# Attention phase 2: new slots, across the 32-head loop, for the next block's input work and the previous block's output work on TensorE, ScalarE and VectorE

A Trainium2 kernel in raw Bass, reviewed for correctness before it was run.

## The reference

~~~python
import numpy as np
import jax
import jax.numpy as jnp
def _softmax(x, axis=-1):
    return jax.nn.softmax(x, axis=axis)
def _gelu(x):
    return jax.nn.gelu(x, approximate=True)
def _silu(x):
    return jax.nn.silu(x)
def _sigmoid(x):
    return jax.nn.sigmoid(x)
def _layernorm(x, axis=-1, eps=1e-05):
    m = jnp.mean(x, axis=axis, keepdims=True)
    v = jnp.var(x, axis=axis, keepdims=True)
    return (x - m) / jnp.sqrt(v + eps)
def _scatter_add(tgt, idx, src, axis=0):
    return tgt.at[idx].add(src)
def _segment_sum(src, seg, n):
    return jax.ops.segment_sum(src, seg, n)
kernel_name = 'mk_seq_postln_d2_jaxref_r8_0e98e3'
def setup_inputs(seed: int=0):
    np.random.seed(seed)
    _w = jnp.asarray
    def _L0_attn_setup():
        import jax, jax.numpy as jnp
        import numpy as np
        B, N, E, H = (1, 512, 256, 16)
        D = E // H
        DEGREE = 4
        LN_EPS = 1e-05
        ROPE_BASE = 10000.0
        def rope_cos_sin(n, d):
            inv_freq = 1.0 / ROPE_BASE ** (jnp.arange(0, d, 2, dtype=jnp.float32) / d)
            t = jnp.arange(n, dtype=jnp.float32)[:, None] * inv_freq[None, :]
            return (jnp.cos(t), jnp.sin(t))
        def apply_rope(x, cos, sin):
            x1, x2 = jnp.split(x, 2, axis=-1)
            c = cos[None, :, None, :]
            s = sin[None, :, None, :]
            return jnp.concatenate([x1 * c - x2 * s, x1 * s + x2 * c], axis=-1)
        def layernorm(x, scale, bias, eps=LN_EPS):
            m = jnp.mean(x, axis=-1, keepdims=True)
            v = jnp.var(x, axis=-1, keepdims=True)
            return (x - m) * jax.lax.rsqrt(v + eps) * scale + bias
        def polynomial_attention(q, k, v, degree, is_causal):
            a = jnp.einsum('bhnd,bhmd->bhnm', q, k) ** degree
            if is_causal:
                a = jnp.tril(a)
            denom = jnp.sum(a, axis=-1, keepdims=True)
            return jnp.einsum('bhnm,bhmd->bhnd', a / denom, v)
        key = jax.random.key(seed)
        k0, k1, k2 = jax.random.split(key, 3)
        x = jax.random.normal(k0, (B, N, E), dtype=jnp.float32)
        w_qkv = jax.random.normal(k1, (E, 3 * E), dtype=jnp.float32) * (1.0 / np.sqrt(E))
        w_out = jax.random.normal(k2, (E, E), dtype=jnp.float32) * (1.0 / np.sqrt(E))
        ln_scale = jnp.ones((D,), dtype=jnp.float32)
        ln_bias = jnp.zeros((D,), dtype=jnp.float32)
        return {'x': x, 'w_qkv': w_qkv, 'w_out': w_out, 'ln_scale': ln_scale, 'ln_bias': ln_bias}
    _L0_attn_in = _L0_attn_setup()
    def _L0_ffn_setup():
        import jax, jax.numpy as jnp
        import numpy as np
        DIM_IN = 256
        DIM_HIDDEN = 1024
        key = jax.random.key(seed)
        k_x, k_g, k_u, k_d = jax.random.split(key, 4)
        s_in = 1.0 / np.sqrt(DIM_IN)
        s_hid = 1.0 / np.sqrt(DIM_HIDDEN)
        x = jax.random.normal(k_x, (4, 256, DIM_IN), dtype=jnp.float32)
        w_gate = jax.random.uniform(k_g, (DIM_HIDDEN, DIM_IN), jnp.float32, -s_in, s_in)
        w_up = jax.random.uniform(k_u, (DIM_HIDDEN, DIM_IN), jnp.float32, -s_in, s_in)
        w_down = jax.random.uniform(k_d, (DIM_IN, DIM_HIDDEN), jnp.float32, -s_hid, s_hid)
        return {'x': x, 'w_gate': w_gate, 'w_up': w_up, 'w_down': w_down}
    _L0_ffn_in = _L0_ffn_setup()
    def _L1_attn_setup():
        import jax, jax.numpy as jnp
        import numpy as np
        HIDDEN = 256
        HEADS = 32
        HEAD_DIM = HIDDEN // HEADS
        MAX_POS = 64
        TABLE = 2 * MAX_POS - 1
        def _rel_bias(rel_pos, seq_len):
            pos = jnp.arange(seq_len)
            rel = pos[None, :] - pos[:, None] + (MAX_POS - 1)
            rel = jnp.clip(rel, 0, TABLE - 1)
            return rel_pos[rel].mean(axis=-1)
        key = jax.random.key(seed)
        k = jax.random.split(key, 6)
        B, S = (16, 64)
        return {'hidden_states': jax.random.normal(k[0], (B, S, HIDDEN), dtype=jnp.float32), 'wq': jax.random.normal(k[1], (HIDDEN, HIDDEN), dtype=jnp.float32) * 0.02, 'wk': jax.random.normal(k[2], (HIDDEN, HIDDEN), dtype=jnp.float32) * 0.02, 'wv': jax.random.normal(k[3], (HIDDEN, HIDDEN), dtype=jnp.float32) * 0.02, 'wo': jax.random.normal(k[4], (HIDDEN, HIDDEN), dtype=jnp.float32) * 0.02, 'rel_pos': jax.random.normal(k[5], (TABLE, HEAD_DIM), dtype=jnp.float32)}
    _L1_attn_in = _L1_attn_setup()
    def _L1_ffn_setup():
        import jax, jax.numpy as jnp
        import numpy as np
        E = 8
        TOP_K = 2
        H = 256
        I = 176
        SI = 704
        key = jax.random.key(seed)
        ks = jax.random.split(key, 9)
        s = lambda fan_in: 1.0 / np.sqrt(fan_in)
        return {'hidden_states': jax.random.normal(ks[0], (4, 256, H), dtype=jnp.float32), 'router_w': jax.random.normal(ks[1], (E, H), dtype=jnp.float32) * s(H), 'w_gate': jax.random.normal(ks[2], (E, H, I), dtype=jnp.float32) * s(H), 'w_up': jax.random.normal(ks[3], (E, H, I), dtype=jnp.float32) * s(H), 'w_down': jax.random.normal(ks[4], (E, I, H), dtype=jnp.float32) * s(I), 'sw_gate': jax.random.normal(ks[5], (H, SI), dtype=jnp.float32) * s(H), 'sw_up': jax.random.normal(ks[6], (H, SI), dtype=jnp.float32) * s(H), 'sw_down': jax.random.normal(ks[7], (SI, H), dtype=jnp.float32) * s(SI), 'shared_gate_w': jax.random.normal(ks[8], (H,), dtype=jnp.float32) * s(H)}
    _L1_ffn_in = _L1_ffn_setup()
    _d = {'L0_attn_x': _L0_attn_in['x'], 'L0_attn_w_qkv': _L0_attn_in['w_qkv'], 'L0_attn_w_out': _L0_attn_in['w_out'], 'L0_attn_ln_scale': _L0_attn_in['ln_scale'], 'L0_attn_ln_bias': _L0_attn_in['ln_bias'], 'L0_ffn_w_gate': _L0_ffn_in['w_gate'], 'L0_ffn_w_up': _L0_ffn_in['w_up'], 'L0_ffn_w_down': _L0_ffn_in['w_down'], 'L1_attn_wq': _L1_attn_in['wq'], 'L1_attn_wk': _L1_attn_in['wk'], 'L1_attn_wv': _L1_attn_in['wv'], 'L1_attn_wo': _L1_attn_in['wo'], 'L1_attn_rel_pos': _L1_attn_in['rel_pos'], 'L1_ffn_router_w': _L1_ffn_in['router_w'], 'L1_ffn_w_gate': _L1_ffn_in['w_gate'], 'L1_ffn_w_up': _L1_ffn_in['w_up'], 'L1_ffn_w_down': _L1_ffn_in['w_down'], 'L1_ffn_sw_gate': _L1_ffn_in['sw_gate'], 'L1_ffn_sw_up': _L1_ffn_in['sw_up'], 'L1_ffn_sw_down': _L1_ffn_in['sw_down'], 'L1_ffn_shared_gate_w': _L1_ffn_in['shared_gate_w']}
    _x0 = _d['L0_attn_x']
    _d['L0_attn_x'] = jax.random.normal(jax.random.fold_in(jax.random.key(seed), 1), (8, 256, 256), dtype=_x0.dtype)
    del _x0
    return _d
def reference(L0_attn_x, L0_attn_w_qkv, L0_attn_w_out, L0_attn_ln_scale, L0_attn_ln_bias, L0_ffn_w_gate, L0_ffn_w_up, L0_ffn_w_down, L1_attn_wq, L1_attn_wk, L1_attn_wv, L1_attn_wo, L1_attn_rel_pos, L1_ffn_router_w, L1_ffn_w_gate, L1_ffn_w_up, L1_ffn_w_down, L1_ffn_sw_gate, L1_ffn_sw_up, L1_ffn_sw_down, L1_ffn_shared_gate_w):
    def _L0_attn_ref(x, w_qkv, w_out, ln_scale, ln_bias):
        import jax, jax.numpy as jnp
        import numpy as np
        B, N, E, H = (1, 512, 256, 16)
        D = E // H
        DEGREE = 4
        LN_EPS = 1e-05
        ROPE_BASE = 10000.0
        def rope_cos_sin(n, d):
            inv_freq = 1.0 / ROPE_BASE ** (jnp.arange(0, d, 2, dtype=jnp.float32) / d)
            t = jnp.arange(n, dtype=jnp.float32)[:, None] * inv_freq[None, :]
            return (jnp.cos(t), jnp.sin(t))
        def apply_rope(x, cos, sin):
            x1, x2 = jnp.split(x, 2, axis=-1)
            c = cos[None, :, None, :]
            s = sin[None, :, None, :]
            return jnp.concatenate([x1 * c - x2 * s, x1 * s + x2 * c], axis=-1)
        def layernorm(x, scale, bias, eps=LN_EPS):
            m = jnp.mean(x, axis=-1, keepdims=True)
            v = jnp.var(x, axis=-1, keepdims=True)
            return (x - m) * jax.lax.rsqrt(v + eps) * scale + bias
        def polynomial_attention(q, k, v, degree, is_causal):
            a = jnp.einsum('bhnd,bhmd->bhnm', q, k) ** degree
            if is_causal:
                a = jnp.tril(a)
            denom = jnp.sum(a, axis=-1, keepdims=True)
            return jnp.einsum('bhnm,bhmd->bhnd', a / denom, v)
        b, n, e = x.shape
        proj = x @ w_qkv
        q, k, v = jnp.split(proj, 3, axis=-1)
        q = q.reshape(b, n, H, D)
        k = k.reshape(b, n, H, D)
        v = v.reshape(b, n, H, D)
        cos, sin = rope_cos_sin(n, D)
        q = apply_rope(q, cos, sin)
        k = apply_rope(k, cos, sin)
        q = q.transpose(0, 2, 1, 3)
        k = k.transpose(0, 2, 1, 3)
        v = v.transpose(0, 2, 1, 3)
        q = layernorm(q, ln_scale, ln_bias)
        k = layernorm(k, ln_scale, ln_bias)
        out = polynomial_attention(q, k, v, DEGREE, True)
        out = out.transpose(0, 2, 1, 3).reshape(b, n, e)
        out = out @ w_out
        return out
    def _L0_ffn_ref(x, w_gate, w_up, w_down):
        import jax, jax.numpy as jnp
        import numpy as np
        DIM_IN = 256
        DIM_HIDDEN = 1024
        gate = jnp.einsum('bsd,hd->bsh', x, w_gate)
        up = jnp.einsum('bsd,hd->bsh', x, w_up)
        gated = jax.nn.silu(gate) * up
        return jnp.einsum('bsh,dh->bsd', gated, w_down)
    def _L1_attn_ref(hidden_states, wq, wk, wv, wo, rel_pos):
        import jax, jax.numpy as jnp
        import numpy as np
        HIDDEN = 256
        HEADS = 32
        HEAD_DIM = HIDDEN // HEADS
        MAX_POS = 64
        TABLE = 2 * MAX_POS - 1
        def _rel_bias(rel_pos, seq_len):
            pos = jnp.arange(seq_len)
            rel = pos[None, :] - pos[:, None] + (MAX_POS - 1)
            rel = jnp.clip(rel, 0, TABLE - 1)
            return rel_pos[rel].mean(axis=-1)
        B, S, _ = hidden_states.shape
        scale = jnp.sqrt(jnp.float32(HEAD_DIM))
        q = (hidden_states @ wq.T).reshape(B, S, HEADS, HEAD_DIM).transpose(0, 2, 1, 3)
        k = (hidden_states @ wk.T).reshape(B, S, HEADS, HEAD_DIM).transpose(0, 2, 1, 3)
        v = (hidden_states @ wv.T).reshape(B, S, HEADS, HEAD_DIM).transpose(0, 2, 1, 3)
        scores = jnp.einsum('bhqd,bhkd->bhqk', q, k) / scale
        scores = scores + _rel_bias(rel_pos, S)[None, None]
        attn = jax.nn.softmax(scores, axis=-1)
        ctx = jnp.einsum('bhqk,bhkd->bhqd', attn, v)
        ctx = ctx.transpose(0, 2, 1, 3).reshape(B, S, HIDDEN)
        return ctx @ wo.T
    def _L1_ffn_ref(hidden_states, router_w, w_gate, w_up, w_down, sw_gate, sw_up, sw_down, shared_gate_w):
        import jax, jax.numpy as jnp
        import numpy as np
        E = 8
        TOP_K = 2
        H = 256
        I = 176
        SI = 704
        B, S, Hd = hidden_states.shape
        x = hidden_states.reshape(-1, Hd)
        shared = jnp.einsum('ts,sh->th', jax.nn.silu(x @ sw_gate) * (x @ sw_up), sw_down)
        logits = x @ router_w.T
        probs = jax.nn.softmax(logits.astype(jnp.float32), axis=-1)
        top_w, top_i = jax.lax.top_k(probs, TOP_K)
        top_w = top_w / jnp.sum(top_w, axis=-1, keepdims=True)
        combine = jnp.sum(jax.nn.one_hot(top_i, E, dtype=x.dtype) * top_w[..., None].astype(x.dtype), axis=1)
        h = jax.nn.silu(jnp.einsum('th,ehi->eti', x, w_gate)) * jnp.einsum('th,ehi->eti', x, w_up)
        expert_out = jnp.einsum('eti,eih->eth', h, w_down)
        routed = jnp.einsum('eth,te->th', expert_out, combine)
        shared_out = jax.nn.sigmoid(x @ shared_gate_w)[:, None] * shared
        return (routed + shared_out).reshape(B, S, Hd)
    x = L0_attn_x
    x = _layernorm(x + _L0_attn_ref(x, L0_attn_w_qkv, L0_attn_w_out, L0_attn_ln_scale, L0_attn_ln_bias), axis=-1)
    x = _layernorm(x + _L0_ffn_ref(x, L0_ffn_w_gate, L0_ffn_w_up, L0_ffn_w_down), axis=-1)
    x = _layernorm(x + _L1_attn_ref(x, L1_attn_wq, L1_attn_wk, L1_attn_wv, L1_attn_wo, L1_attn_rel_pos), axis=-1)
    x = _layernorm(x + _L1_ffn_ref(x, L1_ffn_router_w, L1_ffn_w_gate, L1_ffn_w_up, L1_ffn_w_down, L1_ffn_sw_gate, L1_ffn_sw_up, L1_ffn_sw_down, L1_ffn_shared_gate_w), axis=-1)
    return x
_drawn_inputs = setup_inputs
def setup_inputs(seed=0):
    import zlib
    import numpy as np
    out = dict(_drawn_inputs(seed))
    spreads = {'L0_attn_ln_scale': (1.0, 0.2), 'L0_attn_ln_bias': (0.0, 0.1)}
    factors = {'L1_attn_wq': 8.0, 'L1_attn_wk': 8.0, 'L1_attn_rel_pos': 8.0}
    for name, (base, spread) in spreads.items():
        noise = np.random.default_rng([zlib.crc32(name.encode()), seed]).standard_normal(out[name].shape)
        drawn = base * np.exp(spread * noise) if base else spread * noise
        out[name] = jnp.asarray(drawn.astype(out[name].dtype))
    for name, factor in factors.items():
        out[name] = (out[name] * factor).astype(out[name].dtype)
    return out
~~~

## The kernel before

This version passed the check below.

Parts that the change does not touch are left out, as marked.

~~~python
from contextlib import ExitStack
import concourse.bass as bass
from concourse import mybir
ALU = mybir.AluOpType
ACT = mybir.ActivationFunctionType
F32 = mybir.dt.float32
F32R = mybir.dt.float32r
AX_X = mybir.AxisListType.X
P = 128
T = 2048
E = 256
S = 256
KT = E // P
EPS = 1e-5
ROWS = 2 * S
NBANK = 8
FMIN = -3.0e38
H0, D0 = 16, 16
H2, D2 = 32, 8
MAXPOS = 64
TABLE = 2 * MAXPOS - 1
F1 = 1024
NEXP, IE, SI = 8, 176, 704
TILES1 = F1 // P
TILES3 = -(-(NEXP * IE + SI) // P)
UNIT = 2 * KT * P + E
GATES = NEXP + 1
QSCALE = -float(D2) ** -0.5
def program(nc, x, rope, ln, aw0, wu1, aw2, rel, wu3, router, sel, out):
    with ExitStack() as ctx:
        def sem(name):
            return ctx.enter_context(nc.semaphore(name))
        def sb(name, width, dt=F32):
            return ctx.enter_context(nc.sbuf_tensor(name, [P, width], dt))
# ... lines 35 to 46 left out
        x1 = nc.dram_tensor("x1", [T, E], F32, kind="Internal").ap()
        x2 = nc.dram_tensor("x2", [T, E], F32, kind="Internal").ap()
        x3 = nc.dram_tensor("x3", [T, E], F32, kind="Internal").ap()
        ediag = nc.dram_tensor("ediag", [1, ROWS], F32, kind="Internal").ap()
        with nc.sbuf_tensor("before", [P, (TILES3 - 3) * 2 * UNIT], F32), nc.sbuf_tensor(
                "ring", [P, 4 * UNIT], F32) as ring:
            pass
        WU = ctx.enter_context(nc.sbuf_tensor("WU", [P, TILES3, 2, UNIT], F32R))
        AW = ctx.enter_context(nc.sbuf_tensor("AW", [P, 2, KT, 1024], F32R))
        RT = sb("RT", 9216, F32R)
        G = sb("G", 11392)
# ... lines 58 to 65 left out
        ps = ctx.enter_context(nc.psum_tensor("ps", [P, NBANK, 512], F32))
# ... lines 67 to 70 left out
        OT = G[:, 2560:4608]
        VP = G[:, 4608:5248]
        WORK = G[:, 5248:11392]
        QT = cut(RT, 0, [8, S])
        KTT = cut(RT, 2048, [8, S])
        QS = RT[:, 4096:6144]
        KS = RT[:, 6144:8192]
# ... lines 78 to 91 left out
        HT = {f: cut(v, 2048, [3, 2, 512]) for f, v in hidden.items()}
# ... lines 93 to 123 left out
        SELW = AW[0:2 * GATES].rearrange("p a b c -> p (a b c)")[:, 0:TILES3 * P]
        CWT = AW[0:2 * GATES].rearrange("p a b c -> p (a b c)")[:, TILES3 * P:TILES3 * P + 512]
        ROT, SQ, CEN = (WORK[:, 3072 + 1024 * n:4096 + 1024 * n] for n in range(3))
        ROT2 = SQ
        VS = G[:, 512:1024]
        def v_and_one(f):
            return VP.rearrange("p (t c) -> p t c", t=2)
        B_XT, B_QT, B_KT = 6, 7, 6
        B_V = {0: 7, 2: 6}
        B_QK = {0: (4, 7), 2: (6, 6)}
        B_CT = {0: 5, 2: 7}
        B_Y = {0: 5, 2: 7}
        C_BANKS = {0: (5, 6), 2: (7, 7, 7, 7)}
        LAST_CT, LAST_Y, LAST_C = 0, 1, (0, 1, 0, 1)
# ... lines 138 to 188 left out
        PIECES = 4
        PARTS = {0: 0, 1: PIECES * TILES1, 2: PIECES * TILES1 + iterations[1]}
        LOADS = {0: 0, 1: TILES1, 2: TILES1 + iterations[1]}
        IN_STEPS = 13
        ROUTE_STEPS = 10
        OUT_STEPS = {0: 4, 1: 3, 2: 6, 3: 3}
# ... lines 195 to 218 left out
        def _(sp):
# ... lines 220 to 225 left out
            for f in range(4):
# ... lines 227 to 238 left out
                if f == 0:
                    sp.dma_start(small[0:TABLE, 0:D2], rel).then_inc(rel_loaded, 16)
                    sp.wait_ge(diag_ready, 1)
                    sp.dma_start(ediag, diagonals).then_inc(diag_stored, 16)
# ... lines 243 to 282 left out
                for i in (range(n - 2, n) if nt == 2 else range(n - 1, n)):
                    weights(i)
                    if i == n - 1 and f < 3:
                        sp.wait_ge(xt_turned[f], turns * n)
                        sp.wait_ge(stored[f], 16 * 2 if f == 1 else 16 * 3)
                        if nt == 2:
                            sp.wait_ge(vp_ready[f], n)
# ... lines 290 to 302 left out
        def _(pe):
# ... lines 304 to 307 left out
            def x_turn(f, b):
# ... lines 309 to 313 left out
                m.then_inc(xt_turned[f], 1)
            def qk(f, b, t, halves=range(KT)):
                tok = slice(P * t, P * (t + 1))
                for k in halves:
# ... lines 318 to 329 left out
            def heads_out(f, b, n):
                pe.wait_ge(heads_q[f], 4 * b + n)
                pe.wait_ge(heads_k[f], 4 * b + n)
            def heads(f, b, n, which=range(2)):
                for src, bank, out in [((QS, B_QT, heads_q[f]), (KS, B_KT, heads_k[f]))[w] for w in which]:
                    w = src.bitcast(F32).rearrange("p (t g c) -> p t g c", t=2, g=8)
# ... lines 336 to 341 left out
                    m.then_inc(heads_turned[f], 1)
            def c_turn(f, b, n, groups, last=False):
                if n == 0:
                    pe.wait_ge(o_copied[f], groups // 2 * (b + 1))
# ... lines 346 to 352 left out
                m.then_inc(c_turned[f], 1)
            def ct_turn(f, b, last=False):
                pe.wait_ge(ctx_done[f], len(C_BANKS[f]) * (b + 1))
                for k in range(KT):
# ... lines 357 to 359 left out
                m.then_inc(ct_turned[f], 1)
            def project(f, b, last=False, tiles=range(2)):
                pe.wait_ge(ct_ready[f], b + 1)
                for t in tiles:
# ... lines 364 to 370 left out
            def phase0():
# ... lines 372 to 385 left out
                def mix(i, quad, first, left):
# ... lines 387 to 394 left out
                    for kt in range(2):
                        for j in range(4):
# ... lines 397 to 399 left out
                            m = pe.matmul(ps[32 * j:32 * j + 32, 4 + quad // 2, cols], vp[:, kt, at:at + 32],
                                          pv[:, 0:S] if kt == 0 else pv[:, S:S + P],
                                          start=kt == 0, stop=kt == 1, skip_group_check=True,
                                          tile_position=(0, 32 * j))
                    m.then_inc(mixed0, 1)
                def one(i, first, left):
                    for p in range(H0 // 2):
                        scores(i, p, first)
                        if p % 2 and (p > 1 or not first):
                            mix(i if p > 1 else i - 1, (p // 2 - 1) % 4, first, left)
                        if p == 1:
                            if left:
                                pe.wait_ge(in_step, IN_STEPS * (i + 1) + 6)
                            heads(0, i, 2)
                        if p == 2:
                            heads(0, i, 3)
                            if not first:
                                c_turn(0, i - 1, 0, 4)
                        if p == 3:
                            heads_out(0, i, 4)
                            if not first:
                                c_turn(0, i - 1, 1, 4)
                            if left:
                                v(0, i + 1)
# ... lines 424 to 428 left out
                        if p == 5 and not first:
                            project(0, i - 1)
                        if p == 6 and left:
                            pe.wait_ge(v_staged[0], i + 2)
                            if left > 1:
                                pe.wait_ge(xt_ready[0], i + 3)
                            pe.wait_ge(split_ready[0], 4 * (i + 1) + 4)
                            heads(0, i + 1, 0)
                            if left > 1:
                                pe.wait_ge(o_copied[0], 2 * i + 1)
                                qk(0, i + 2, 0)
                        if p == 7 and left:
                            heads(0, i + 1, 1)
                            if left > 1:
                                pe.wait_ge(heads_q[0], 4 * (i + 1) + 2)
                                qk(0, i + 2, 1)
                x_turn(0, 0)
                pe.wait_ge(xt_ready[0], 1)
                for t in range(2):
                    qk(0, 0, t)
                pe.wait_ge(in_step, 6)
                v(0, 0)
# ... lines 451 to 457 left out
                pe.wait_ge(split_ready[0], 4)
                heads(0, 0, 0)
                qk(0, 1, 0)
                heads(0, 0, 1)
                pe.wait_ge(heads_q[0], 2)
                qk(0, 1, 1)
                passes(pe, n, one)
                mix(n - 1, H0 // 4 - 1, False, 0)
                for c in range(2):
                    c_turn(0, n - 1, c, 4, True)
            def phase2():
                pe.wait_ge(out_step[1], OUT_STEPS[1] * (iterations[1] - 1) + 2)
# ... lines 470 to 481 left out
                def turn(i, h, first):
                    pe.wait_ge(prob_ready, H2 * i + h + 1)
                    if h >= 2 or not first:
                        taken(pe, i, h - 2)
                    for kt in range(2):
                        for t in range(2):
                            m = pe.transpose(ps[:, 2 + h % 2, S * kt + P * t:S * kt + P * (t + 1)],
                                             prob(h)[:, t, P * kt:P * (kt + 1)], ident[:])
                    m.then_inc(probT_turned, 1)
                def mix(i, quad, first):
                    if quad == 0:
                        pe.wait_ge(vp_ready[2], i + 1)
                    if quad % 2 == 0 and (quad >= 4 or not first):
                        pe.wait_ge(o_copied[2], 4 * i + quad // 2 - 1)
                    taken(pe, i, 4 * quad + 2)
                    taken(pe, i, 4 * quad + 3)
                    for kt in range(2):
                        for j in range(4):
                            h = 4 * quad + j
                            at = (D2 + 1) * h
                            m = pe.matmul(ps[32 * j:32 * j + 32, 4 + quad // 2 % 2, S * (quad % 2):S * (quad % 2 + 1)],
                                          vp[:, kt, at:at + 32], probT(h)[:, kt, :], start=kt == 0, stop=kt == 1,
                                          skip_group_check=True, tile_position=(0, 32 * j))
                    m.then_inc(mixed2, 1)
                def one(i, first, left):
                    for h in range(H2):
                        scores(i, h, first)
                        if h >= 2 or not first:
                            turn(i, h - 2, first)
                        if h % 4 == 3 and (h > 3 or not first):
                            mix(i if h > 3 else i - 1, (h - 7) // 4 % 8, first)
                        if h in (1, 2, 4, 5):
                            heads(2, i, 2 + h // 4, [(h - 1) % 3])
                        if h == 6:
                            heads_out(2, i, 4)
                            if left:
                                x_turn(2, i + 1)
                        if h in (9, 10) and left:
                            pe.wait_ge(xt_ready[2], i + 2)
                            qk(2, i + 1, 0, [h - 9])
                        if h in (8, 12, 14, 16) and not first:
                            c_turn(2, i - 1, max(h, 10) // 2 - 5, 8)
                        if h in (14, 15) and left:
                            pe.wait_ge(split_ready[2], 4 * (i + 1) + 2)
                            qk(2, i + 1, 1, [h - 14])
                        if h == 18 and not first:
                            ct_turn(2, i - 1)
                        if h in (20, 21) and left:
                            pe.wait_ge(split_ready[2], 4 * (i + 1) + 4)
                            v(2, i + 1, [h - 20])
                        if h in (22, 24) and not first:
                            project(2, i - 1, False, [h // 2 - 11])
                        if h == 27 and left:
                            pe.wait_ge(v_staged[2], i + 2)
                            if not first:
                                pe.wait_ge(out_step[2], OUT_STEPS[2] * (i - 1) + 5)
                        if h in (27, 28, 30, 31) and left:
                            heads(2, i + 1, (h - 27) // 3, [h % 3])
                passes(pe, n, one)
                for h in (H2 - 2, H2 - 1):
                    turn(n - 1, h, False)
                mix(n - 1, H2 // 4 - 1, False)
                for c in range(4):
                    c_turn(2, n - 1, c, 8, True)
            x_turn_attention = x_turn
            def feed_forward(f, tiles):
                def gate_up(i, j):
                    if j >= 2:
                        pe.wait_ge(prod_ready[f], tiles * i + j - 1)
                    for n, ready in enumerate((gate_ready[f], up_ready[f])):
                        for k in range(KT):
                            c = slice((n * KT + k) * P, (n * KT + k + 1) * P)
                            m = product3(pe, ps[:, 2 + 2 * (j % 2) + n, :], WU[:, j, 0, c], WU[:, j, 1, c],
                                         XT_f[f][0][:, k, :], XT_f[f][1][:, k, :], k == 0, k == KT - 1)
                        m.then_inc(ready, 1)
                    if f == 3:
                        if j == 0:
                            logits_turned(i)
                        if j == 1:
                            router_columns(i)
                            spread(j - 1)
                        if j >= 1:
                            spread(j)
                def spread(j):
                    pe.matmul(ps[:, 7 - j % 2, :], SELW[:, P * j:P * (j + 1)], CWT, start=True, stop=True
                              ).then_inc(wcol_ready, 1)
                def down(i, j, first):
                    pe.wait_ge(hid_ready[f], tiles * i + j + 1)
                    if j == 0:
                        if first:
                            pe.wait_ge(out_step[f - 1], OUT_STEPS[f - 1] * iterations[f - 1] - 1)
                        else:
                            pe.wait_ge(z_done[f], i)
                    hh, hl = HT[f][:, j % 3, 0, :], HT[f][:, j % 3, 1, :]
# ... lines 576 to 609 left out
                def start_attention(j):
# ... lines 611 to 613 left out
                    if j == 3:
                        pe.wait_ge(xt_ready[2], 1)
                        qk(2, 0, 0)
                    if j == 5:
                        pe.wait_ge(split_ready[2], 2)
                        qk(2, 0, 1)
                    if j == 6:
                        pe.wait_ge(split_ready[2], 4)
                        v(2, 0)
                    if j == 7:
                        pe.wait_ge(v_staged[2], 1)
                        heads(2, 0, 0)
                def one(i, first, left):
                    last = not left
# ... lines 628 to 633 left out
                    if first and f == 3:
                        project(f - 1, iterations[f - 1] - 1, True)
                        pe.wait_ge(sel_ready, 1)
                    gate_up(i, 1)
                    if first and f == 1:
                        project(f - 1, iterations[f - 1] - 1, True)
                    for j in range(2, tiles):
                        if j == tiles - 1 and f == 3:
# ... lines 642 to 652 left out
                    if f == 1 and last:
                        heads(2, 0, 1)
                x_turn(0, 0)
                x_turn(0, 1)
# ... lines 657 to 666 left out
        def _(act):
            def halves(bank):
                return ps[:, bank, :].rearrange("p (k t) -> p k t", k=2)
            def x_hi(f, b):
                act.wait_ge(xt_turned[f], b + 1)
                act.copy(XT_a[0], halves(B_XT)).then_inc(xt_hi[f], 1)
            def q_heads(f, b, n):
                act.wait_ge(heads_turned[f], 8 * b + 2 * n + 1)
                act.copy(QT[:, 2 * n:2 * n + 2, :], halves(B_QT)).then_inc(heads_q[f], 1)
# ... lines 676 to 678 left out
            def place_v(f, b, first, h, d):
                act.wait_ge(v_staged[f], b + 1)
                act.wait_ge(vp_ones, f // 2 + 1)
                if not first:
                    act.wait_ge(mixed0 if f == 0 else mixed2, h // 4 * b)
                o = v_and_one(f)[:, :, 0:h * (d + 1)].rearrange("p t (h c) -> p t h c", h=h)
                act.copy(o[:, :, :, 0:d], VS.rearrange("p (t h d) -> p t h d", t=2, h=h)).then_inc(vp_ready[f], 1)
            def hi_parts(b, t):
                act.wait_ge(qk_ready[2], 2 * b + t + 1)
                src = ps[:, B_QK[2][t], :].rearrange("p (w h d) -> p w h d", w=2, h=H2)
                for w, (dst, places) in enumerate(((QS, (0, 2)), (KS, (0, 1)))):
                    d5 = dst.rearrange("p (t h s d) -> p t h s d", t=2, h=H2, s=4)
                    for s in places:
                        act.mul(d5[:, t, :, s, :], src[:, w], QSCALE if w == 0 else 1.0).then_inc(split_hi[2], 1)
            def context_hi(f, b, last=False):
                act.wait_ge(ct_turned[f], b + 1)
                act.copy(CT_a[0], halves(LAST_CT if last else B_CT[f])).then_inc(ct_hi[f], 1)
            def phase0():
                act.wait_ge(half_ready, 2)
# ... lines 698 to 703 left out
                def deviation(b):
                    act.wait_ge(in_step, IN_STEPS * b + 9)
                    act.activation(hrs, hvar, ACT.Sqrt, scale=1.0 / D0, bias=eps_col).then_inc(head_std, 1)
                def hi_parts(b):
                    act.wait_ge(in_step, IN_STEPS * b + 13)
                    n5 = SQ.rearrange("p (t w h d) -> p t w h d", t=2, w=2, h=H0)
# ... lines 710 to 713 left out
                def turned_heads(b, n):
                    q_heads(0, b, n)
                    act.wait_ge(heads_turned[0], 8 * b + 2 * n + 2)
                    act.copy(KTT[:, 2 * n:2 * n + 2, :], halves(B_KT)).then_inc(heads_k[0], 1)
                def quartic(i, p, first):
# ... lines 719 to 721 left out
                    act.square(P4(p), U(p)).then_inc(quartic_odd, 1)
                def outputs(b, n):
                    act.wait_ge(mixed0, H0 // 4 * b + 2 * n + 2)
                    act.copy(OT[:, 512 * n:512 * (n + 1)], ps[:, 4 + n, :]).then_inc(o_copied[0], 1)
                def one(i, first, left):
                    for p in range(H0 // 2):
                        act.wait_ge(score_ready[0], H0 // 2 * i + p + 1)
                        if p >= 2 or not first:
                            if p % 2:
                                act.wait_ge(quartic_odd, H0 // 4 * i + p // 2)
                            else:
                                act.wait_ge(quartic_even, H0 // 4 * i + p // 2)
                        b = 2 * (p % 2)
# ... lines 735 to 737 left out
                        if p == 1:
                            if not first:
                                outputs(i - 1, 1)
                            turned_heads(i, 2)
                        if p == 2:
# ... lines 743 to 754 left out
                        if p == 5 and left:
                            hi_parts(i + 1)
                        if p == 6:
                            outputs(i, 0)
                            if left:
                                turned_heads(i + 1, 0)
                        if p == 7 and left:
                            turned_heads(i + 1, 1)
                x_hi(0, 0)
                stage_v(0, 0)
                x_hi(0, 1)
                centred_squares(0)
                deviation(0)
                hi_parts(0)
                for q in range(2):
                    turned_heads(0, q)
                passes(act, n, one)
                quartic(n - 1, H0 // 2 - 1, False)
                outputs(n - 1, 1)
            def phase2():
                n = iterations[2]
                def exponential(i, h, first):
                    act.wait_ge(biased_ready, H2 * i + h + 1)
                    for t in range(2):
                        k = 2 * (h % 4) + t
                        m = act.activation(prob(h)[:, t, :], prob(h)[:, t, :], ACT.Exp, scale=-1.0,
                                           bias=mneg[:, k:k + 1])
                    m.then_inc(prob_ready, 1)
                def take(i, h, first):
                    act.wait_ge(probT_turned, H2 * i + h + 1)
                    if h >= 8 or not first:
                        act.wait_ge(mixed2, H2 // 4 * i + (h - 8) // 4 + 1)
                    act.copy(probT(h), halves(2 + h % 2)).then_inc(probT_act, 1)
                def one(i, first, left):
                    for h in range(H2):
                        exponential(i, h, first)
                        if on_act(h - 2) and (h >= 2 or not first):
                            take(i, h - 2, first)
                        if h in (2, 5):
                            q_heads(2, i, 2 + h // 5)
                        if h == 6:
                            place_v(2, i, first, H2, D2)
                        if h == 7 and left:
                            x_hi(2, i + 1)
                        if h == 19 and not first:
                            context_hi(2, i - 1)
                        if left:
                            if h in (11, 16):
                                hi_parts(i + 1, (h - 11) // 5)
                            if h == 22:
                                stage_v(2, i + 1)
                            if h in (28, 31):
                                q_heads(2, i + 1, (h - 28) // 3)
                passes(act, n, one)
                take(n - 1, H2 - 1, False)
            x_hi_attention = x_hi
            def feed_forward(f, tiles):
                def x_hi(b, k):
                    act.wait_ge(xt_turned[f], KT * b + k + 1)
                    act.copy(XT_f[f][0][:, k, :], ps[:, 6 + k, :]).then_inc(xt_hi[f], 1)
                def one(i, first, left):
                    last = not left
                    if f == 3:
                        act.wait_ge(lgT_turned, i + 1)
                        act.copy(lgT, ps[0:GATES, 6, :]).then_inc(lgT_ready, 1)
                        if first:
                            context_hi(2, iterations[2] - 1, True)
                        act.wait_ge(lg_ready, i + 1)
                        act.activation(ex, lg, ACT.Exp).then_inc(ex_ready, 1)
                    def silu(j):
                        act.wait_ge(gate_ready[f], tiles * i + j + 1)
                        act.activation(sg[:, j % 2, :], ps[:, 2 + 2 * (j % 2), :], ACT.Silu).then_inc(silu_ready[f], 1)
                    def hidden_hi(j):
                        act.wait_ge(prod_ready[f], tiles * i + j + 1)
                        if j >= 3:
                            act.wait_ge(down_done[f], tiles * i + j - 2)
                        act.copy(HT[f][:, j % 3, 0, :], hf[:, j % 3, :]).then_inc(hid_hi[f], 1)
                    def start_attention(j):
                        if j == 3:
                            x_hi_attention(2, 0)
                        if j in (4, 6):
                            hi_parts(0, j // 2 - 2)
                        if j == 7:
                            stage_v(2, 0)
                    silu(0)
                    if first and f == 1:
# ... lines 841 to 853 left out
                    if f == 1 and last:
                        q_heads(2, 0, 0)
                        q_heads(2, 0, 1)
                    if not last:
                        x_hi(i + 1, 0)
# ... lines 859 to 870 left out
        def _(dve):
            def halves(bank):
                return ps[:, bank, :].rearrange("p (k t) -> p k t", k=2)
            def step(count, value, m, alone=False):
                m.then_inc(count, 1)
                dve.wait_ge(count, value)
# ... lines 877 to 898 left out
            def x_lo(f, b):
                dve.wait_ge(xt_hi[f], b + 1)
                dve.tensor_tensor(XT_a[1], halves(B_XT), XT_a[0].bitcast(F32), ALU.subtract).then_inc(xt_ready[f], 1)
            def context(f, b, n, d, last=False):
                nb = len(C_BANKS[f])
                dve.wait_ge(c_turned[f], nb * b + n + 1)
                v = ps[:, LAST_C[n] if last else C_BANKS[f][n], :].rearrange("p (h c) -> p h c", c=32)
                r = rden[:, 16 * n:16 * (n + 1)].unsqueeze(2)
                step(out_step[f], OUT_STEPS[f] * b + n + 1, dve.reciprocal(r, v[:, :, d:d + 1]))
                t, part = divmod(n, nb // 2)
                o = ctx_a[:, t, 16 * d * part:16 * d * (part + 1)].rearrange("p (h c) -> p h c", h=16)
                dve.tensor_tensor(o, v[:, :, 0:d], r.to_broadcast([P, 16, d]), ALU.mult).then_inc(ctx_done[f], 1)
            def context_lo(f, b, last=False):
                dve.wait_ge(ct_hi[f], b + 1)
                dve.tensor_tensor(CT_a[1], halves(LAST_CT if last else B_CT[f]), CT_a[0].bitcast(F32), ALU.subtract).then_inc(ct_ready[f], 1)
            x_lo_attention = x_lo
            def lo_parts_2(b, t):
                src = ps[:, B_QK[2][t], :].rearrange("p (w h d) -> p w h d", w=2, h=H2)
                dve.wait_ge(split_hi[2], 8 * b + 4 * t + 4)
# ... lines 918 to 923 left out
                m.then_inc(split_ready[2], 2)
            def k_heads(b, n):
                dve.wait_ge(heads_turned[2], 8 * b + 2 * n + 2)
                dve.tensor_copy(KTT[:, 2 * n:2 * n + 2, :], halves(B_KT)).then_inc(heads_k[2], 1)
            def phase0():
                dve.wait_ge(rel_loaded, 16)
                dve.tensor_reduce(small[0:TABLE, 15:16], small[0:TABLE, 0:D2], AX_X, ALU.add).then_inc(rel_mean, 1)
                dve.wait_ge(rel_mean, 1)
                dve.tensor_scalar(small[0:TABLE, 16:17], small[0:TABLE, 15:16], -1.0 / D2, None, ALU.mult
# ... lines 933 to 991 left out
                def one(i, first, left):
# ... lines 993 to 1000 left out
                    if not first:
                        context(0, i - 1, 0, D0)
                    if left:
                        scaled(i + 1)
                    if not first:
                        context(0, i - 1, 1, D0)
                    quartic(i, 4, first)
                    if not first:
# ... lines 1009 to 1030 left out
                lo_parts(0)
                rope_half(1, 0)
                passes(dve, n, one)
                for c in range(2):
                    context(0, n - 1, c, D0, True)
            def phase2():
                nbv = nb[:].rearrange("p (t k) -> p t k", t=2)
                n = iterations[2]
                def least(i, h, first):
                    dve.wait_ge(score_ready[2], H2 * i + h + 1)
                    if h >= 4 or not first:
                        dve.wait_ge(probT_turned, H2 * i + h - 3)
                    apart(dve)
                    for t in range(2):
                        k = 2 * (h % 4) + t
                        m = dve.tensor_tensor_reduce(prob(h)[:, t, :], ps[:, h % 2, S * t:S * (t + 1)],
                                                     nbv[:, t, :], 1.0, -FMIN, ALU.add, ALU.min, mneg[:, k:k + 1])
                    m.then_inc(biased_ready, 1)
                def take(i, h, first):
                    dve.wait_ge(probT_turned, H2 * i + h + 1)
                    if h >= 8 or not first:
                        dve.wait_ge(mixed2, H2 // 4 * i + (h - 8) // 4 + 1)
                    dve.tensor_copy(probT(h), halves(2 + h % 2)).then_inc(probT_dve, 1)
                def outputs(b, n, first=False):
                    dve.wait_ge(mixed2, H2 // 4 * b + 2 * n + 2)
                    if n == 0 and not first:
                        dve.wait_ge(c_turned[2], 4 * b)
                    dve.tensor_copy(OT[:, 512 * n:512 * (n + 1)], ps[:, 4 + n % 2, :]).then_inc(o_copied[2], 1)
                def one(i, first, left):
                    for h in range(H2):
                        least(i, h, first)
                        if not on_act(h - 3) and (h >= 3 or not first):
                            take(i, h - 3, first)
                        if h in (3, 6):
                            k_heads(i, 1 + h // 3)
                        if h == 5 and not first:
                            outputs(i - 1, 3)
                        if h == 8 and left:
                            x_lo(2, i + 1)
                        if h in (19, 22, 29):
                            outputs(i, (h - 13) // 8 if h > 19 else 0, first)
                        if not first:
                            if h in (9, 13, 15, 17):
                                context(2, i - 1, max(h, 11) // 2 - 5, D2)
                            if h == 20:
                                context_lo(2, i - 1)
                            if h == 25:
                                dve.wait_ge(y_ready[2], i)
                                add(2, i - 1, 2, xr_a, (B_Y[2],))
                            if h == 27:
                                norm(2, i - 1, 2, xr_a, xo_a)
                        if left:
                            if h in (12, 18):
                                lo_parts_2(i + 1, (h - 12) // 6)
                            if h in (29, 31):
                                k_heads(i + 1, (h - 29) // 2)
                passes(dve, n, one)
                take(n - 1, H2 - 2, False)
                outputs(n - 1, 3)
                for c in range(4):
                    context(2, n - 1, c, D2, True)
            def feed_forward(f, tiles):
                def x_lo(b, k):
                    dve.wait_ge(xt_hi[f], KT * b + k + 1)
                    dve.tensor_tensor(XT_f[f][1][:, k, :], ps[:, 6 + k, :], XT_f[f][0][:, k, :].bitcast(F32), ALU.subtract
                                      ).then_inc(xt_ready[f], 1)
                def one(i, first, left):
                    before = iterations[f - 1] - 1
                    if f == 3:
                        if first:
                            context_lo(2, before, True)
                        route(i)
                    def product(j):
                        dve.wait_ge(silu_ready[f], tiles * i + j + 1)
                        dve.wait_ge(up_ready[f], tiles * i + j + 1)
                        up, s, h = ps[:, 3 + 2 * (j % 2), :], sg[:, j % 2, :], hf[:, j % 3, :]
                        if f == 1:
                            dve.tensor_tensor(h, up, s, ALU.mult).then_inc(prod_ready[f], 1)
                        else:
                            dve.tensor_tensor(tt[:, j % 3, :], up, s, ALU.mult).then_inc(prod_u, 1)
                            dve.wait_ge(prod_u, tiles * i + j + 1)
                            dve.wait_ge(wcol_ready, tiles * i + j + 1)
                            dve.tensor_tensor(h, ps[:, 7 - j % 2, :], tt[:, j % 3, :], ALU.mult).then_inc(prod_ready[f], 1)
                    def hidden_lo(j):
                        dve.wait_ge(hid_hi[f], tiles * i + j + 1)
                        dve.tensor_tensor(HT[f][:, j % 3, 1, :], hf[:, j % 3, :], HT[f][:, j % 3, 0, :].bitcast(F32),
                                          ALU.subtract).then_inc(hid_ready[f], 1)
                    product(0)
                    if not first:
# ... lines 1120 to 1122 left out
                    for j in range(1, tiles):
# ... lines 1124 to 1130 left out
                        if f == 1 and not left:
                            if j == 3:
                                x_lo_attention(2, 0)
                            if j in (4, 6):
                                lo_parts_2(0, j // 2 - 2)
                    hidden_lo(tiles - 1)
                    if f == 1 and not left:
                        k_heads(0, 0)
                        k_heads(0, 1)
                    if left:
                        x_lo(i + 1, 0)
# ... lines 1142 to 1151 left out
            def route(i):
                dve.wait_ge(lg_turned, i + 1)
                raw = ps[:, 7, 0:4 * GATES].rearrange("p (t g) -> p t g", t=4)
                step(route_step, ROUTE_STEPS * i + 1, dve.tensor_reduce(den, raw[:, :, 0:NEXP], AX_X, ALU.max))
                dve.tensor_tensor(lg[:, :, 0:NEXP], raw[:, :, 0:NEXP], den.unsqueeze(2).to_broadcast([P, 4, NEXP]), ALU.subtract)
                dve.tensor_scalar(lg[:, :, NEXP:GATES], raw[:, :, NEXP:GATES], -1.0, None, ALU.mult).then_inc(lg_ready, 1)
                dve.wait_ge(ex_ready, i + 1)
                apart(dve)
                for t in range(4):
                    m = dve.max(top[:, t, :], ex[:, t, 0:NEXP])
                step(route_step, ROUTE_STEPS * i + 2, m)
                step(route_step, ROUTE_STEPS * i + 3, dve.memset(top[:, :, 2:8], -5.0), alone=True)
# ... lines 1164 to 1260 left out
def kernel(**inputs):
# ... lines 1262 to 1302 left out
    for name, v in arrays.items():
        v = np.ascontiguousarray(v)
        in_map[f"in_{name}"] = v
        args.append(nc.dram_tensor(f"in_{name}", v.shape, mybir.dt.from_np(v.dtype), kind="ExternalInput").ap())
    out = nc.dram_tensor("out_x", (T, E), F32, kind="ExternalOutput").ap()
# ... lines 1308 to 1311 left out
~~~

## The change

The change re-times the side work that phase 2 threads through its 32-head loop. The evacuation of the head transposes and the previous block's context transposes start earlier. The next block's x transpose, q/k projection and v projection move later and are spaced more evenly. ScalarE and VectorE slots shift to match, so that each consumer sits next to its producer and no engine stalls. The arithmetic and the bank assignment stay the same.

~~~diff
--- before.py
+++ after.py
@@ -511,33 +511,33 @@
                         if h % 4 == 3 and (h > 3 or not first):
                             mix(i if h > 3 else i - 1, (h - 7) // 4 % 8, first)
                         if h in (1, 2, 4, 5):
                             heads(2, i, 2 + h // 4, [(h - 1) % 3])
-                        if h == 6:
+                        if h == 8:
                             heads_out(2, i, 4)
                             if left:
                                 x_turn(2, i + 1)
-                        if h in (9, 10) and left:
+                        if h in (12, 13) and left:
                             pe.wait_ge(xt_ready[2], i + 2)
-                            qk(2, i + 1, 0, [h - 9])
-                        if h in (8, 12, 14, 16) and not first:
-                            c_turn(2, i - 1, max(h, 10) // 2 - 5, 8)
-                        if h in (14, 15) and left:
+                            qk(2, i + 1, 0, [h - 12])
+                        if h in (6, 10, 14, 18) and not first:
+                            c_turn(2, i - 1, h // 4 - 1, 8)
+                        if h in (16, 17) and left:
                             pe.wait_ge(split_ready[2], 4 * (i + 1) + 2)
-                            qk(2, i + 1, 1, [h - 14])
-                        if h == 18 and not first:
+                            qk(2, i + 1, 1, [h - 16])
+                        if h == 21 and not first:
                             ct_turn(2, i - 1)
-                        if h in (20, 21) and left:
+                        if h in (20, 22) and left:
                             pe.wait_ge(split_ready[2], 4 * (i + 1) + 4)
-                            v(2, i + 1, [h - 20])
-                        if h in (22, 24) and not first:
-                            project(2, i - 1, False, [h // 2 - 11])
-                        if h == 27 and left:
+                            v(2, i + 1, [h // 2 - 10])
+                        if h in (24, 25) and not first:
+                            project(2, i - 1, False, [h - 24])
+                        if h == 28 and left:
                             pe.wait_ge(v_staged[2], i + 2)
                             if not first:
                                 pe.wait_ge(out_step[2], OUT_STEPS[2] * (i - 1) + 5)
-                        if h in (27, 28, 30, 31) and left:
-                            heads(2, i + 1, (h - 27) // 3, [h % 3])
+                        if h >= 28 and left:
+                            heads(2, i + 1, (h - 28) // 2, [h % 2])
                 passes(pe, n, one)
                 for h in (H2 - 2, H2 - 1):
                     turn(n - 1, h, False)
                 mix(n - 1, H2 // 4 - 1, False)
@@ -789,23 +789,23 @@
                     for h in range(H2):
                         exponential(i, h, first)
                         if on_act(h - 2) and (h >= 2 or not first):
                             take(i, h - 2, first)
-                        if h in (2, 5):
-                            q_heads(2, i, 2 + h // 5)
-                        if h == 6:
+                        if h in (1, 4):
+                            q_heads(2, i, 2 + h // 4)
+                        if h == 5:
                             place_v(2, i, first, H2, D2)
                         if h == 7 and left:
                             x_hi(2, i + 1)
-                        if h == 19 and not first:
+                        if h == 20 and not first:
                             context_hi(2, i - 1)
                         if left:
-                            if h in (11, 16):
-                                hi_parts(i + 1, (h - 11) // 5)
+                            if h in (12, 16):
+                                hi_parts(i + 1, (h - 12) // 4)
                             if h == 22:
                                 stage_v(2, i + 1)
-                            if h in (28, 31):
-                                q_heads(2, i + 1, (h - 28) // 3)
+                            if h in (28, 30):
+                                q_heads(2, i + 1, (h - 28) // 2)
                 passes(act, n, one)
                 take(n - 1, H2 - 1, False)
             x_hi_attention = x_hi
             def feed_forward(f, tiles):
@@ -1060,31 +1060,31 @@
                     for h in range(H2):
                         least(i, h, first)
                         if not on_act(h - 3) and (h >= 3 or not first):
                             take(i, h - 3, first)
-                        if h in (3, 6):
-                            k_heads(i, 1 + h // 3)
-                        if h == 5 and not first:
+                        if h in (2, 5):
+                            k_heads(i, 2 + h // 5)
+                        if h == 4 and not first:
                             outputs(i - 1, 3)
                         if h == 8 and left:
                             x_lo(2, i + 1)
-                        if h in (19, 22, 29):
-                            outputs(i, (h - 13) // 8 if h > 19 else 0, first)
+                        if h in (19, 21, 29):
+                            outputs(i, (19, 21, 29).index(h), first)
                         if not first:
-                            if h in (9, 13, 15, 17):
-                                context(2, i - 1, max(h, 11) // 2 - 5, D2)
-                            if h == 20:
+                            if h in (7, 11, 14, 18):
+                                context(2, i - 1, (7, 11, 14, 18).index(h), D2)
+                            if h == 21:
                                 context_lo(2, i - 1)
                             if h == 25:
                                 dve.wait_ge(y_ready[2], i)
                                 add(2, i - 1, 2, xr_a, (B_Y[2],))
                             if h == 27:
                                 norm(2, i - 1, 2, xr_a, xo_a)
                         if left:
-                            if h in (12, 18):
-                                lo_parts_2(i + 1, (h - 12) // 6)
-                            if h in (29, 31):
-                                k_heads(i + 1, (h - 29) // 2)
+                            if h in (13, 17):
+                                lo_parts_2(i + 1, (h - 13) // 4)
+                            if h in (28, 30):
+                                k_heads(i + 1, (h - 28) // 2)
                 passes(dve, n, one)
                 take(n - 1, H2 - 2, False)
                 outputs(n - 1, 3)
                 for c in range(4):
~~~

## The check

The check is the build for the chip, then a run in the instruction-level simulator with its race detector on. The run must end, and the outputs must be finite and agree with the reference within bounds. The ways it can end:

A. it passes
B. a data race: two accesses to the same memory (SBUF, PSUM or DRAM) that nothing orders, a PSUM bank conflict among them
C. a semaphore race: a wait that different increments can meet, or an increment or clear that is not ordered with a wait and can change what the wait sees
D. deadlock or hang: instructions wait on each other for ever, whether the build finds the cycle, the simulator stops, or the run times out
E. NaN or inf turns up in an output or on the way
F. wrong values: finite, but they differ from the reference by more than the check allows
G. a read of memory that was never written or still holds another tile's data, or an access out of bounds
H. the build refuses the kernel: no space, an operand or instruction that the hardware rules do not allow, or a check of the builder such as low-precision accumulation
I. the chip stops the program with an error

## The review, before the run

Only slots move, so the risks are bank reuse that relied on the old order, and cyclic waits. Below, i is the current block and "h=k" is an engine's k-th head slot.

**Bank 6 (K heads, x, qk, v).**
- The last K heads are written at PE h=5 and copied by `k_heads(i, 3)` at DVE h=5.
- `x_turn` at h=8 follows `heads_out(2, i, 4)`.
- qk tile 0 at h=12,13 waits `xt_ready >= i+2`.
- qk tile 1 at h=16,17 waits `split_ready >= 4(i+1)+2`.
- v at h=20,22 waits `4(i+1)+4`.
- The next heads wait `v_staged >= i+2` at h=28.
- Every reuse is ordered.

**Bank 7 (Q heads, four context turns, ct, y).**
- The last Q heads, `heads(2, i, 3, [0])`, are still written at PE h=4. ScalarE reads them with `act.copy(QT[...], halves(B_QT)).then_inc(heads_q[f], 1)`, now at ACT h=4, bringing `heads_q` to 4i+4.
- The next writer is `c_turn(2, i - 1, 0, 8)`, since `C_BANKS[2]` is all 7. It was at h=8, behind the `heads_out` at h=6. It is now at h=6, and `heads_out` is at h=8.
- So the visible wait on `heads_q >= 4i+4` comes after the overwrite.

Other paths that might order that copy before the context turn:
- The wait shown in `c_turn` is `o_copied >= 4i`. It comes from DVE `outputs(i - 1, 3)` at h=4, which waits on `mixed2`, not on ScalarE's Q copy.
- `turn(i, 4)` at PE h=6 waits `prob_ready >= 32i+5`. That is `exponential(i, 4)`, issued on ScalarE before `q_heads(2, i, 3)`.
- `taken(pe, i, 2)` waits for VectorE's `take(i, 2)`, which does not wait for the Q copy.
- The K transpose at h=5 can only wait for bank 6's evacuation.

No visible edge covers the copy. For i ≥ 1, TensorE may write bank 7 while ScalarE still reads 512 columns of it. The Trainium skill's PSUM page says a TensorE write beside a ScalarE read in one bank and quadrant is a collision, and that semaphores must guard by bank. The hidden lines of `c_turn` could close this. Phase 0 also puts `heads_out` outside `c_turn`, which suggests they do not.

The rest of bank 7 holds. Later context turns follow contexts at DVE h=7,11,14,18, though their `ctx_done` wait is presumably in the hidden lines. `ct_turn` at h=21 waits `ctx_done >= 4i`. `project` at h=24,25 waits `ct_ready`. The heads at h=28 wait `out_step >= 6(i-1)+5`, from the add at DVE h=25.

**Indices.** `h // 4 - 1` over 6,10,14,18 gives 0..3. `h // 2 - 10` over 20,22 gives 0,1. `(h - 28) // 2` with `h % 2` gives Q0,K0,Q1,K1. ScalarE 1,4 and VectorE 2,5 give n=2,3. Increment counts are unchanged.

**Deadlock.**
- ACT h=7 waits for PE h=8, which needs probabilities up to head 6 and takes up to head 4.
- ACT h=12, 16 and 20 wait for PE h=13, 17 and 21; each needs only earlier ACT and DVE work.
- DVE h=28 waits for PE h=29, whose `taken` of head 25 is met by ACT h=27.
- DVE h=30 waits for PE h=31, which needs head 27's take, from ACT h=29, and `o_copied >= 4i+2` from DVE h=21.
- DVE h=19 needs `c_turned >= 4i`, from PE h=18.
- No cycle appears.

**Buffers.** `place_v` at ACT h=5 waits `mixed2 >= 8i`, met at PE h=3, and quad 0 at h=7 waits `vp_ready`. QS and KS are rewritten only after `qk_ready`, long after the last heads read them. QT and KTT columns are rewritten after their scores, ordered by `heads_turned`. The arithmetic does not change.

Least trust: bank 7 between `q_heads(2, i, 3)` and `c_turn(2, i - 1, 0, 8)`.

A 20%, B 70%, C 2%, D 4%, E 0.5%, F 2%, G 0.5%, H 0.5%, I 0.5%

Forecast: B

## The result

The version failed with a data race.

~~~text
PsumBankConflict: PSUM bank conflict (core 0): PE WRITE(ps) and the earlier Activation READ(ps) both use PSUM bank 7, partitions 0-31, and nothing orders them: the earlier instruction is Activation instruction #454 and engine PE is only synchronized with Activation instructions through #453. Two engines may not access one 2048-byte PSUM bank within the same 32-partition quadrant at the same time, reads included and whether or not their bytes overlap (here partitions 0-127 on Activation and 0-127 on PE): the bank is one single-ported RAM per partition and the hardware does not arbitrate. On trn2 the NEFF runs to completion and NRT reports TRAINIUM_NC_ERROR_TYPE_PSUM_COLLISION (NRT_EXEC_COMPLETED_WITH_ERR, code 1004), a colliding read can return corrupted data and a colliding Activation or DVE write is mostly dropped; measured for every pairing of a PE write, an Activation read or write and a DVE read or write in one block, clean across quadrants and across banks. Order the two with a semaphore wait, or put them on different banks. (neuron-cc's scheduler fences such pairs, in a pass concourse does not run; Tile serializes the accesses to each PSUM bank.)
Prior Instruction I-7000 : ACT TensorCopy wait:S[heads_turned2]>=R[Activation_tmp_6997] out=[dt.float32r@RT_set+1536:[[9216, 128], [1, 512]]] in=[dt.float32@ps_set+3584:[[4096, 128], [1, 512]]]  update:S[heads_q2]++1
Current Instruction I-2712 :  PE Matmult wait:S[o_copied2]>=R[PE_tmp_2570] out=[dt.float32@ps_set+3584:[[4096, 128], [1, 128]]] in=[dt.float32@ident_set:[[128, 128], [1, 128]], dt.float32@G_set+2560:[[11392, 128], [1, 128]]] start_tensor_calc=True stop_tensor_calc=True is_transpose=True tile_size=(128, 128) tile_position=(0, 0) 
~~~

## The repair

A later version passed the same check. Against the failing version:

~~~diff
--- before.py
+++ after.py
@@ -506,22 +506,22 @@
                 def one(i, first, left):
                     for h in range(H2):
                         scores(i, h, first)
                         if h >= 2 or not first:
                             turn(i, h - 2, first)
                         if h % 4 == 3 and (h > 3 or not first):
                             mix(i if h > 3 else i - 1, (h - 7) // 4 % 8, first)
                         if h in (1, 2, 4, 5):
                             heads(2, i, 2 + h // 4, [(h - 1) % 3])
-                        if h == 8:
+                        if h == 6:
                             heads_out(2, i, 4)
-                            if left:
-                                x_turn(2, i + 1)
+                        if h == 8 and left:
+                            x_turn(2, i + 1)
                         if h in (12, 13) and left:
                             pe.wait_ge(xt_ready[2], i + 2)
                             qk(2, i + 1, 0, [h - 12])
                         if h in (6, 10, 14, 18) and not first:
                             c_turn(2, i - 1, h // 4 - 1, 8)
                         if h in (16, 17) and left:
                             pe.wait_ge(split_ready[2], 4 * (i + 1) + 2)
                             qk(2, i + 1, 1, [h - 16])
                         if h == 21 and not first:
~~~

## Why

The fault is a missing order on PSUM bank 7 between ScalarE's copy of the last Q heads and TensorE's first context transpose.

**The two instructions in the message**
- The earlier one is an ACT copy that reads `ps_set+3584` and writes `RT_set+1536`. With 512 columns per bank, 3584 / 512 = 7, so it reads bank 7.
- `QT` starts at `RT` column 0 and has 256 columns per row, so `QT[:, 2 * n:2 * n + 2, :]` starts at column 512·n. Since 1536 = 512·3, this is `q_heads(2, i, 3)`. The update `S[heads_q2]++1` agrees.
- The current one is a PE transpose of `G_set+2560`, where `OT` begins, into `ps_set+3584`. It waits on `o_copied2`, and in the lines shown `c_turn` makes that wait under `if n == 0:`. It is `c_turn(2, i - 1, 0, 8)`.

**How the order was lost**
- Before the change, TensorE ran `heads_out(2, i, 4)` at h = 6 and the first `c_turn` at h = 8. `heads_out` waits for `heads_q >= 4i + 4`, which the n = 3 copy supplies.
- The change moved `heads_out` to h = 8 with `x_turn`. The new list `if h in (6, 10, 14, 18) and not first:` moved the first `c_turn` to h = 6. The wait now follows the write it was protecting.
- What remains at PE h = 6 does not cover the copy. `turn(i, 4)` waits for `prob_ready`, raised by `exponential(i, 4)`. On ScalarE that comes before `q_heads(2, i, 3)` in the same slot, h = 4.
- `o_copied` in phase 2 is raised by VectorE's `outputs`, which waits on `mixed2` and, for n = 0, on `c_turned`, not on this copy.
- This matches the message: the copy is Activation #454, and PE is synchronized only through #453.

**The repair**
- `if h == 6:` with `heads_out(2, i, 4)` restores the wait. In the body of `one` this clause stands ahead of the `c_turn` clause, so at h = 6 TensorE waits for the copy's own increment and then writes bank 7.
- This cures the fault. The increment comes from the reading instruction itself, so the read has ended before the write starts.
- `if h == 8 and left:` keeps `x_turn` in the slot it had in the failing version. It does not remove the conflict. `x_turn` on bank 6 stays protected, because `heads_out` also waits for `heads_k` and now runs earlier on the same engine.
- All the other retimed slots are unchanged in the version that passed, the first `c_turn` at h = 6 included: that move exposed the copy only together with the move of `heads_out`.

**Not settled:** the message gives no value of `i`. The call needs `not first`, so it cannot be the first block. Nothing shown says whether the two accesses would overlap in time in a given run, only that nothing orders them.

## On a chip

Yes, whenever the two accesses overlap in time. The Trainium skill's PSUM page reports that a TensorE write racing a ScalarE read in one bank and quadrant raises `PSUM_COLLISION`, ends with status 1004 and can give the reader wrong data. By the code, the transpose writes 128 of the 512 columns the copy reads, so it can also overwrite columns the copy still has to read; how often they would meet on a chip is not shown.

## The review in hindsight

The review was right and named the exact pair. The deciding step was: "It is now at h=6, and `heads_out` is at h=8. So the visible wait on `heads_q >= 4i+4` comes after the overwrite."

It then tried to close the suspicion through other waits TensorE passes by h = 6: `o_copied`, `prob_ready`, `taken` and the K transpose. For the one that leads back to ScalarE, `prob_ready`, it compared its place with the Q copy inside ScalarE's slot h = 4. It comes ahead of the copy, which is what the tool's "only synchronized with Activation instructions through #453" says.

Its remaining doubt rested on the hidden lines of `c_turn`. It argued from phase 0, where `heads_out` stands outside `c_turn`, that they were unlikely to help. The message and the repair, which leaves `c_turn` alone, bear that out. Its findings that the other slots were safe agree with the later version passing with them unchanged. No real flaw shows.

## What to carry to other kernels

When work is moved between slots of a pipelined loop, list for each PSUM bank its readers and its next writer in the new order, and find the wait that stands between them. A wait placed as its own call may guard more than the work it sits beside: here `heads_out` guarded `c_turn` on bank 7 as well as `x_turn` on bank 6, and moving it later with `x_turn` while `c_turn` moved earlier exposed bank 7. A wait on an earlier instruction of the reading engine does not cover the read; check that the increment comes from the read itself or from something ordered after the read's completion. A nop that merely follows the read on its engine does not signal that completion.
